# A change to a kernel

A Trainium2 kernel in raw Bass. Each change is traced through the code before it is run; then its result is given, and at the end why.

## The inputs

From the reference program:

~~~python
kernel_name = 'mk_gnn_resnorm_d2_gnn_r8_2a0757'
~~~

The reference program's inputs, by name, type and shape:

~~~text
x: float32 [12500, 128]
src: int32 [200000]
dst: int32 [200000]
edge_attr_128: float32 [200000, 128]
L0_gnn_W_l: float32 [128, 128]
L0_gnn_W_r: float32 [128, 128]
L0_gnn_att: float32 [4, 32]
L0_gnn_bias: float32 [128]
L0_gnn_ln_gamma: float32 [128]
L0_gnn_ln_beta: float32 [128]
L1_gnn_W1: float32 [128, 128]
L1_gnn_b1: float32 [128]
L1_gnn_W2: float32 [128, 128]
L1_gnn_b2: float32 [128]
~~~

## The kernel

This version passes the check below. Parts that the changes do not touch are left out, as marked.

~~~python
from contextlib import ExitStack
import concourse.bass as bass
from concourse import mybir
F32 = mybir.dt.float32
I32 = mybir.dt.int32
ALU = mybir.AluOpType
ACT = mybir.ActivationFunctionType
AX = mybir.AxisListType
P = 128
D = 128
H = 4
C = D // H
T = 8
G = P * T
U = 4
UP = 10
R = 5
HC = C + 1
WC = H * HC + H
NA = 48
DW = D + H
PITCH = 144
BIG = 2.0 ** 112
GAT_SLOPE, MLP_SLOPE, EPS = 0.2, 0.01, 1e-5
SOFT_LINKS = 5
EXTRA = 0
LAST = 2
REAL = 12500
SPAN = 2 * P
LAG = 1
BACK = 3
AHEAD = 1
class Group:
    def __init__(self, j, c, u=U):
        self.j, self.c, self.u = j, c, u
    def __add__(self, n):
        return Group(self.j, self.c + n, self.u)
    def times(self, a, b=0):
        return a * self.c + b if self.j is None else self.j * (self.u * a) + (a * self.c + b)
    def use(self, a, b, ring=U):
        at = a * (self.c // ring) + b
        return at if self.j is None else self.j * (a * (self.u // ring)) + at
    def at_least(self, n):
        return self.j is not None or self.c >= n
# ... lines 45 to 54 left out
def sweep(eng, groups, step, ends=None, layer=0, back=1):
# ... lines 56 to 67 left out
def walk(eng, tag, groups, step, back, extra=0, wants=()):
# ... lines 69 to 95 left out
def wait_alone(eng, waits, sem, value):
    eng.wait_ge(sem, value)
    eng.sem_inc(waits, 1)
class Chain:
    def __init__(self, eng, sem):
        self.eng, self.sem, self.base, self.n = eng, sem, 0, 0
    def at(self, base, n=0):
        self.base, self.n = base, n
    def mark(self, ins):
        self.n += 1
        ins.then_inc(self.sem, 1)
    def link(self, ins):
        self.mark(ins)
        self.eng.wait_ge(self.sem, self.base + self.n)
def build(nc, a, out, edges, groups, blocks):
# ... lines 111 to 116 left out
    with ctx:
# ... lines 118 to 123 left out
        sums_table = nc.dram_tensor("sums_table", (nodes + P, WC), F32, kind="Internal").ap()
        e_table = nc.dram_tensor("e_table", (nodes, H), F32, kind="Internal").ap()
        x1_table = nc.dram_tensor("x1_table", (nodes, D), F32, kind="Internal").ap()
        rows = [sb(f"rows{s}", [P, T, PITCH]) for s in range(U)]
        ident = sb("ident", [P, P])
# ... lines 129 to 138 left out
        bias, gamma, beta, b2 = (sb(n, [P, D]) for n in ("bias", "gamma", "beta", "b2"))
# ... lines 140 to 150 left out
        spots = groups // U + LAST
        homes = sb("homes", [1, spots + 2], I32)
# ... lines 153 to 167 left out
        logits, fwd, run = (sb(n, [P, H * T]) for n in ("logits", "fwd", "run"))
# ... lines 169 to 194 left out
        pool_waits, pe_waits, v_waits, sp_waits, act_waits = (
            nc.alloc_semaphore(n) for n in ("pool_waits", "pe_waits", "v_waits", "sp_waits", "act_waits"))
        sems = {}
        def S(name):
            if name not in sems:
                sems[name] = nc.alloc_semaphore(name)
            return sems[name]
        def end_phase(*kept):
            ending = [n for n in sems if n not in kept]
            nc.clear_and_free_semaphores([sems[n] for n in ending])
            nc.all_engine_barrier()
            for n in ending:
                del sems[n]
# ... lines 208 to 228 left out
        def heads_of(t):
            return t.rearrange("p b (h c) -> p b h c", h=H)
        def two(t):
            return t[:, :].unsqueeze(1).to_broadcast([P, 2, D])
# ... lines 233 to 237 left out
                def load(q):
                    if q.at_least(2 * R):
                        sp.wait_ge(S("x_taken"), q.times(1, 1 - 2 * R))
                    s = q.c % (2 * R)
                    sp.dma_start(ring_x[s], x_pair[q.times(1)]).then_inc(S(f"x_in{s}"), 16)
# ... lines 243 to 256 left out
            def _(pool):
                pool.memset(ident[:, :], 0.0).then_inc(S("ident0"), 1)
                pool.wait_ge(S("ident0"), 1)
                pool.affine_select(out=ident[:, :], in_=ident[:, :], compare_op=ALU.not_equal, fill=1.0,
                                   base=0, pattern=[[-1, P]], channel_multiplier=1).then_inc(S("ident_ready"), 1)
                pool.iota(iota_i[:, :], pattern=[[1, P]], base=0, channel_multiplier=0).then_inc(S("iota_ready"), 1)
                pool.iota(ids_i[:, :], pattern=[[P, blocks]], base=0, channel_multiplier=1)\
                    .then_inc(S("iota_ready"), 1)
                def add_linear(q):
                    pool.wait_ge(S("self_summed"), q.times(1, 1))
                    e_of = e_self_pair[:, q.times(1)]
                    pool.tensor_tensor(e_of, e_of, ring_w[q.c % R][:, :, D:DW], ALU.add).then_inc(S("e_made"), 1)
                node_loop(pool, pairs, [(add_linear, 0)])
# ... lines 270 to 340 left out
                def link(ins):
                    nonlocal done
                    done += 1
                    ins.then_inc(S("node_chain"), 1)
                    v.wait_ge(S("node_chain"), done)
# ... lines 346 to 416 left out
        SET = 1864
        room = sums[:, :, :].rearrange("p b k -> p (b k)")
        msets = room[:, 3 * groups * T:3 * groups * T + (1 + LAST) * SET].rearrange("p (f w) -> p f w", w=SET)
        at_x, at_xl, at_sums, at_pair, at_tmp, at_stat = 0, 256, 520, 792, 808, 816
        at_agg, at_self, at_norm, at_out = 840, 1096, 1352, 1608
        def piece(k, at, width=2 * D):
            return msets[:, k, at:at + width]
        def in_two(t):
            return t.rearrange("p (b d) -> p b d", b=2)
        def sums_of(k0, k1):
            return msets[:, k0:k1, at_sums:at_sums + 2 * WC].rearrange("p f (b k) -> p f b k", b=2)
        def pair_of_weights(k0, k1):
            return msets[:, k0:k1, at_pair:at_pair + 4 * H].rearrange("p f (k b) -> p f k b", k=2)
        flat_h = [t[:, :, :].rearrange("p t d -> p (t d)") for t in ph]
        sum_bank = [flat_h[1][:, 0:2 * D], flat_h[1][:, 0:2 * D], flat_h[0][:, 0:2 * D], pT1[:, 0:2 * D]]
        out_of_bank = [flat_h[1][:, 512:512 + 2 * D], flat_h[1][:, 512:512 + 2 * D], flat_h[0][:, 512:512 + 2 * D], pT2[:, 0:2 * D]]
        def at_rows(table, eng, start, width):
            at = eng.snap(start, min_val=0, max_val=nodes - SPAN)
            return bass.AP(table.tensor, at * width, [[2 * width, P], [1, 2 * width]])
        def load_rows(eng, start, k, landed):
            for at, table, width in ((at_x, a["x"], D), (at_xl, xl_table, DW), (at_pair + 2 * H, e_table, H)):
                eng.dma_start(piece(k, at, 2 * width), at_rows(table, eng, start, width)).then_inc(S(landed), 16)
        def stats_at(k0, k1):
            return msets[:, k0:k1, at_stat:at_stat + 24].rearrange("p f (b s) -> p f b s", b=2)
        def merge_phase(g):
# ... lines 442 to 460 stand in the diff
            sp.dma_start(dst_near[s][:, :], bass.AP(a["dst"].tensor, g.times(G), [[T, P], [1, T + 2]]))\
              .then_inc(S(f"near_in0{s}"), 16)
            sp.dma_start(dst_row[s][:, 0:G + 2], bass.AP(a["dst"].tensor, g.times(G), [[0, P], [1, G + 2]]))\
# ... lines 464 to 469 left out
        with nc.Block() as block:
            @block.sync
            def _(sp):
                base, n, n_more, home = (sp.alloc_register(r) for r in ("sp_base", "sp_n", "sp_n_more", "sp_home"))
# ... lines 474 to 477 left out
                def step(g, near):
                    if g.j is None and g.c >= groups:
                        return
                    if merge_phase(g) == 3:
# ... lines 482 to 484 left out
                        wait_alone(sp, sp_waits, S("m_residual"), m.times(1, 1))
# ... lines 486 to 488 left out
                    span = near(g)
# ... lines 490 to 500 left out
                last_homes = [sp.alloc_register(f"sp_home{k}") for k in range(LAST)]
# ... lines 502 to 509 left out
            def _(pool):
                with pool.Fori(0, groups // U) as j:
                    for s in range(U):
                        wait_alone(pool, pool_waits, S(f"src_in0{s}"), j * 16 + 16)
                        wait_alone(pool, pool_waits, S(f"rows_free0{s}"), j + 1)
                        for t in range(T):
                            pool.indirect_dma_start(rows[s][:, t, 0:DW], None, xl_table[:, :],
                                                    bass.IndirectOffsetOnAxis(ap=src_idx[s][:, t:t + 1], axis=0))\
                                .then_inc(S(f"gathered0{s}"), 16)
            @block.tensor
            def _(pe):
# ... lines 521 to 528 left out
                pe.sem_inc(S("m_residual"), 1)
# ... lines 530 to 556 left out
                def attend(g):
# ... lines 558 to 560 left out
                    for t in range(T):
                        if t % 4 == 0:
                            pe.wait_ge(S("relu_ready"), g.times(2, 1 + t // 4))
                        ins = pe.matmul(out_t[:, t, :], relu_h[0][:, t, :], att_heads[:, :], start=(t == 0), stop=(t == T - 1))
# ... lines 565 to 569 left out
                def sum_up(g, span):
                    w = wmsg[g.c % 2]
                    def visit(k):
                        pe.reg_add(n_win, n_win, 1)
                        for t in range(T):
                            ins = pe.matmul(pA[k][:, 0:WC], edge_of[k][:, t, :], w[:, t, :],
                                            start=(t == 0), stop=(t == T - 1))
                        return ins
                    def further():
                        pe.reg_add(n_sum, n_sum, 1)
                        wait_alone(pe, pe_waits, S("edge_more_made"), count(n_sum))
                        visit(1).then_inc(S("edge_more_used"), 1)
                        wait_alone(pe, pe_waits, S("edge_more_used"), count(n_sum) + 1)
                        pe.sem_inc(S("summed"), 1)
                        wait_alone(pe, pe_waits, S("win_ready"), count(n_win))
                    further_windows(pe, n, span, further)
                    pe.wait_ge(S("edge_of_made"), g.times(1, 1))
                    ins = visit(0)
                    if not (g.j is None and g.c + 2 >= groups):
                        ins = turn_pens(g + 2)
                    ins.then_inc(S("summed"), 1)
                def pick_last(g):
# ... lines 592 to 612 stand in the diff
                def step(g, near):
                    more = not (g.j is None and g.c >= groups)
                    beyond = not (g.j is None and g.c + 1 >= groups)
# ... lines 616 to 622 left out
                    if more:
# ... lines 624 to 626 left out
                        pe.transpose(pT1[0:H, P:2 * P], run_h[:, :, 0], ident[:, :]).then_inc(S("ends_across"), 1)
                    if beyond:
                        targets(g + 1, near(g + 1))
                    if more:
                        wait_alone(pe, pe_waits, S("carry_ready"), g.times(1, 1))
# ... lines 632 to 642 left out
                    if g.at_least(1):
                        pick_last(g + -1)
# ... lines 645 to 660 stand in the diff
                act.reg_mov(n_win, 0)
                act.reg_mov(n_out, 0)
                count = lambda r: act.snap(r, min_val=1, max_val=1 << 20)
                home = act.alloc_register("act_home")
                act.sem_inc(S("x1_out"), 16)
# ... lines 666 to 704 stand in the diff
                   .then_inc(S("win_out"), 16)
                def relu(g):
                    for half, k in enumerate(range(0, T, 4)):
                        h = ph[0][:, k:k + 4, :]
                        act.wait_ge(S("h_ready"), g.times(2, half + 1))
                        act.activation(relu_h[0][:, k:k + 4, :], h, ACT.Relu, scale=1.0 - GAT_SLOPE)\
# ... lines 711 to 714 left out
                def keep(g, span, between):
                    def visit(k):
                        act.reg_add(n_win, n_win, 1)
                        act.reg_add(n_out, n_out, 16)
                        act.wait_ge(S("summed"), count(n_win))
                        act.wait_ge(S("win_out"), count(n_out))
                        act.activation(win[:, :], pA[k][:, 0:WC], ACT.Copy).then_inc(S("win_ready"), 1)
                        if k == 0 and not (g.j is None and g.c + 2 >= groups):
                            take_pens()
                        if merge_phase(g + 1) == 1:
                            wait_alone(act, act_waits, S("m_sums_in"), merge_of(g + 1).times(16, 16))
                        act.wait_ge(S("win_ready"), count(n_win))
                        at = act.snap(node, min_val=0, max_val=nodes - 1)
# ... lines 728 to 754 left out
                def node_one_hot(g):
                    of = node_of[g.c % 2][:, :]
                    act.wait_ge(S("distance_made"), g.times(1, 1))
                    act.activation(of, of, ACT.Relu, scale=-1.0, bias=one[:, :]).then_inc(S("node_of_made"), 1)
                def step(g, near):
# ... lines 760 to 776 left out
                    def exp_now():
                        if not (g.j is None and g.c >= groups):
                            exponentials(g)
# ... lines 780 to 788 stand in the diff
                        exp_now()
                        act.wait_ge(S("first_turned"), 2)
# ... lines 791 to 793 left out
                        enlarge(g + 2)
                    if merge_phase(g) == 4:
# ... lines 796 to 835 stand in the diff
                    "v_n", "v_n_hide", "v_n_hide_link", "v_n_sum", "v_n_sum_link"))
                for r in (n_hide, n_hide_link, n_sum, n_sum_link):
                    v.reg_mov(r, 0)
                count = lambda r: v.snap(r, min_val=1, max_val=1 << 20)
                for s in range(U):
                    v.sem_inc(S(f"rows_free0{s}"), 1)
                v.sem_inc(S("dst_taken0"), U)
                v.sem_inc(S("src_taken0"), U)
# ... lines 844 to 851 left out
                def further_one_hots(g, span):
                    s = g.c % U
                    first, ids = first_node[:, s:s + 1], dst_row[s][:, 1:1 + G].rearrange("n (p t) -> n p t", t=T)
                    def further():
                        v.reg_add(n_hide, n_hide, 1)
                        wait_alone(v, v_waits, S("node_of_made"), g.times(1, 1))
                        wait_alone(v, v_waits, S("node_more_used"), count(n_hide))
                        v.tensor_scalar(first, first, float(P), None, ALU.add).then_inc(S("more_chain"), 1)
# ... lines 860 to 909 left out
                def edge_one_hot(g, span):
# ... lines 911 to 914 left out
                    one_hot = lambda k: v.tensor_tensor(edge_of[k][:, :, :], dst_rel[:, :].unsqueeze(2).to_broadcast([P, T, P]),
                                                        near_row.unsqueeze(1).to_broadcast([P, T, P]), ALU.is_equal)
                    def further():
                        v.reg_add(n_sum, n_sum, 1)
                        wait_alone(v, v_waits, S("edge_more_used"), count(n_sum))
                        one_hot(1).then_inc(S("edge_more_made"), 1)
                        wait_alone(v, v_waits, S("edge_more_made"), count(n_sum))
                        v.tensor_scalar(dst_rel[:, :], dst_rel[:, :], -float(P), None, ALU.add)\
                         .then_inc(S("rel_chain"), 1)
                        wait_alone(v, v_waits, S("rel_chain"), count(n_sum))
                    further_windows(v, n, span, further)
                    one_hot(0).then_inc(S("edge_of_made"), 1)
                def shift(g):
# ... lines 928 to 935 left out
                    v.tensor_tensor(w[:, :, H * HC:WC], top[:, :, :].rearrange("p h t -> p t h"),
                                    is_last[g.c % 2][:, :].unsqueeze(2).to_broadcast([P, T, H]), ALU.mult)
                    v.tensor_tensor(shifted[:, :, T], from_f[:, :, 0], top[:, :, 0], ALU.subtract)
                    v.tensor_tensor(shifted[:, :, 0:T], by_head(logit), top[:, :, :], ALU.subtract)\
                     .then_inc(S("shifted_ready"), 1)
# ... lines 941 to 1038 stand in the diff
                def step(g, near):
                    last = g + -1
                    more = not (g.j is None and g.c >= groups)
# ... lines 1042 to 1074 left out
                    if phase == 1:
                        merge_weigh(m, 0, 1)
                    if phase == 2:
                        merge_root(m, 0, 1, "m_a")
# ... lines 1079 to 1092 stand in the diff
                        links[0] += 1
# ... lines 1094 to 1114 stand in the diff
        rel_all = rooms[:, 2 * groups * T:3 * groups * T].rearrange("p (g t) -> p g t", t=T)
        by_tile = [t[:, :].rearrange("p (t n) -> p t n", t=T) for t in node_of]
        edge_buf = [edge_of[0][:, :, :], edge_of[1][:, :, :], by_tile[0], by_tile[1]]
# ... lines 1118 to 1126 left out
        left = starts[:, windows:windows + 2]
        def in_range(g, n):
            return g.j is not None or 0 <= g.c < n
        with nc.Block() as block:
            @block.sync
            def _(sp):
                sp.dma_start(dst_all, bass.AP(a["dst"].tensor, 1, [[T, P], [G, groups], [1, T]])).then_inc(S("dsts_in"), 16)
                def rows_of(start):
                    at = sp.snap(start, min_val=0, max_val=nodes - P)
                    return bass.AP(x1_table.tensor, at * D, [[D, P], [1, D]])
                def load(g, parts=P):
                    s = g.c % U
                    sp.wait_ge(S("neigh_summed"), g.times(1, 1))
                    if g.at_least(BACK):
                        sp.dma_start(src_idx[s][:, :], bass.AP(a["src"].tensor, g.times(G), [[T, P], [1, T]]))\
                          .then_inc(S(f"src_in1{s}"), 16)
                    src = bass.AP(a["edge_attr"].tensor, g.times(G * D), [[T * D, parts], [1, T * D]])
                    sp.dma_start(attr[s][0:parts].rearrange("p t d -> p (t d)"), src).then_inc(S(f"attr_in{s}"), 16)
# ... lines 1145 to 1158 left out
            def _(pool):
                with pool.Fori(0, groups // U) as j:
                    for s in range(U):
                        wait_alone(pool, pool_waits, S(f"src_in1{s}"), j * 16 + 16)
                        for t in range(T):
                            pool.indirect_dma_start(rows[s][:, t, 0:D], None, x1_table[:, :],
                                                    bass.IndirectOffsetOnAxis(ap=src_idx[s][:, t:t + 1], axis=0))\
                                .then_inc(S(f"gathered1{s}"), 16)
            @block.tensor
            def _(pe):
# ... lines 1169 to 1171 left out
                def visit(bank, s, one_hot):
                    for k, m in enumerate((attr[s], rows[s][:, :, 0:D])):
                        for t in range(T):
                            ins = pe.matmul(bank, m[:, t, :], one_hot[:, t, :], start=(k == 0 and t == 0),
# ... lines 1176 to 1377 left out
    groups = -(-edges // (U * G)) * U
# ... lines 1379 to 1387 left out
    for name, of in (("W_l", "L0_gnn_W_l"), ("W_r", "L0_gnn_W_r"), ("bias", "L0_gnn_bias"), ("gamma", "L0_gnn_ln_gamma"),
                     ("beta", "L0_gnn_ln_beta"), ("W1", "L1_gnn_W1"), ("b1", "L1_gnn_b1"), ("W2", "L1_gnn_W2"),
                     ("b2", "L1_gnn_b2")):
# ... lines 1391 to 1398 left out
~~~

## The check

Each version is built for the chip and then run in the instruction-level simulator with its race detector on. The run must end, and the outputs must be finite and agree with the reference within bounds. A version can fail by a data race, a semaphore race, a deadlock, NaN or inf, wrong values, a read of memory that it has not written, or a refusal by the build. The simulator fills memory that was never written with NaN and refuses most reads of bytes that still belong to an earlier tile.

## Change 1, to the kernel above

~~~diff
--- before.py
+++ after.py
@@ -442,19 +442,104 @@
             return 0 if not g.at_least(1) else (g.c - 1) % U + 1
         def merge_of(g):
             return Group(g.j, (g.c - 1) // U, 1)
-        final = Group(None, groups // U, 1)
+        act_last = []
         neigh_t = xr[:, :, :].rearrange("p b d -> p (b d)")
         clear = -(-((blocks + 1) * P) // (groups // U))
-        def left_over(eng, tag, body, left, size):
-            span = [eng.alloc_register(f"{tag}_start"), eng.alloc_register(f"{tag}_count")]
+        def left_over(eng, tag, body, left, size, span=None):
             n, n16 = eng.alloc_register(f"{tag}_n"), eng.alloc_register(f"{tag}_n16")
-            eng.load(span, left)
+            if span is None:
+                span = [eng.alloc_register(f"{tag}_start"), eng.alloc_register(f"{tag}_count")]
+                eng.load(span, left)
             eng.reg_mov(n16, 16)
             def one_window():
                 body(span[0], lambda: eng.snap(n, min_val=1, max_val=1 << 20), lambda: eng.snap(n16, min_val=1, max_val=1 << 20))
                 eng.reg_add(span[0], span[0], size)
                 eng.reg_add(n16, n16, 16)
             further_windows(eng, n, span, one_window)
+        def add_up(pe, bank, parts):
+            for k, part in enumerate(parts):
+                ins = pe.matmul(bank, ident[:, :], part, start=(k == 0), stop=(k == len(parts) - 1))
+            return ins
+        def combine(pe, k):
+            return add_up(pe, in_two(sum_bank[k]), [in_two(piece(k, at_x)), two(bias), in_two(piece(k, at_agg)),
+                                                in_two(piece(k, at_self))])
+        def residual(pe, k):
+            return add_up(pe, in_two(out_of_bank[k]), [in_two(piece(k, at_x)), two(beta), in_two(piece(k, at_norm))])
+        def load_sums(act, start, k, landed):
+            act.dma_start(piece(k, at_sums, 2 * WC), at_rows(sums_table, act, start, WC)).then_inc(S(landed), 16)
+        def raise_pair(act, k0, k1):
+            both = msets[:, k0:k1, at_pair:at_pair + 4 * H]
+            return act.activation(both, both, ACT.Exp)
+        def scaled(act, k, of, bank):
+            st = piece(k, at_stat, 24).rearrange("p (b s) -> p b s", b=2)
+            for b in range(2):
+                ins = act.activation(in_two(of)[:, b, :], in_two(bank)[:, b, :], ACT.Identity,
+                                     bias=st[:, b, 10:11], scale=st[:, b, 9:10])
+            return ins
+        def guess(act, k0, k1, tag, n):
+            st = stats_at(k0, k1)
+            act.wait_ge(S(f"{tag}_var_eps"), n)
+            act.activation(st[:, :, :, 11], st[:, :, :, 8], ACT.Ln).then_inc(S(f"{tag}_log"), 1)
+            act.wait_ge(S(f"{tag}_log"), n)
+            act.activation(st[:, :, :, 9], st[:, :, :, 11], ACT.Exp, scale=-0.5).then_inc(S(f"{tag}_guess"), 1)
+        def weights_in(v, k0, k1, link):
+            su, pair = sums_of(k0, k1), pair_of_weights(k0, k1)
+            n = k1 - k0
+            den = su[:, :, :, 0:H * HC].rearrange("p f b (h k) -> p f b h k", k=HC)[:, :, :, :, C]
+            by_node = lambda t: t.rearrange("p f (b h) -> p f b h", b=2)
+            tmp, own, self_ = msets[:, k0:k1, at_tmp:at_tmp + 2 * H], pair[:, :, 0, :], pair[:, :, 1, :]
+            link(v.tensor_scalar(by_node(tmp), den, 0.0, -BIG, ALU.is_le, ALU.mult))
+            link(v.tensor_tensor(by_node(own), su[:, :, :, H * HC:WC], by_node(tmp), ALU.add))
+            link(v.tensor_tensor(tmp, own, self_, ALU.max))
+            return v.tensor_tensor(pair, pair, tmp.unsqueeze(2).to_broadcast([P, n, 2, 2 * H]), ALU.subtract)
+        def weights_out(v, k0, k1, link):
+            su, pair = sums_of(k0, k1), pair_of_weights(k0, k1)
+            n = k1 - k0
+            den = su[:, :, :, 0:H * HC].rearrange("p f b (h k) -> p f b h k", k=HC)[:, :, :, :, C]
+            by_node = lambda t: t.rearrange("p f (b h) -> p f b h", b=2)
+            tmp, own, self_ = msets[:, k0:k1, at_tmp:at_tmp + 2 * H], pair[:, :, 0, :], pair[:, :, 1, :]
+            link(v.tensor_tensor(by_node(tmp), den, by_node(own), ALU.mult))
+            link(v.tensor_tensor(tmp, tmp, self_, ALU.add))
+            link(v.reciprocal(tmp, tmp))
+            link(v.tensor_tensor(pair, pair, tmp.unsqueeze(2).to_broadcast([P, n, 2, 2 * H]), ALU.mult))
+        def weighted(v, k):
+            pair = pair_of_weights(k, k + 1)
+            spread = lambda i: pair[:, 0, i, :].rearrange("p (b h) -> p b h", b=2).unsqueeze(3).to_broadcast([P, 2, H, C])
+            num = sums_of(k, k + 1)[:, 0, :, 0:H * HC].rearrange("p b (h k) -> p b h k", k=HC)[:, :, :, 0:C]
+            v.tensor_tensor(heads_of(in_two(piece(k, at_agg))), num, spread(0), ALU.mult)
+            own = piece(k, at_xl, 2 * DW).rearrange("p (b d) -> p b d", b=2)[:, :, 0:D]
+            return v.tensor_tensor(heads_of(in_two(piece(k, at_self))), heads_of(own), spread(1), ALU.mult)
+        def stats_of(v, k, bank):
+            st = piece(k, at_stat, 24).rearrange("p (b s) -> p b s", b=2)
+            for b in range(2):
+                ins = v.bn_stats(st[:, b, 0:6], in_two(bank)[:, b, :])
+            return ins
+        def variances(v, k0, k1, tag, n):
+            wait_alone(v, v_waits, S(f"{tag}_stats"), n)
+            for k in range(k0, k1):
+                st = piece(k, at_stat, 24).rearrange("p (b s) -> p b s", b=2)
+                for b in range(2):
+                    ins = v.bn_aggr(st[:, b, 6:8], st[:, b, 0:6])
+            ins.then_inc(S(f"{tag}_var"), 1)
+            st = stats_at(k0, k1)
+            v.wait_ge(S(f"{tag}_var"), n)
+            v.tensor_scalar(st[:, :, :, 8], st[:, :, :, 7], EPS, None, ALU.add).then_inc(S(f"{tag}_var_eps"), 1)
+        def statistics(v, k, bank, tag, n):
+            stats_of(v, k, bank).then_inc(S(f"{tag}_stats"), 1)
+            variances(v, k, k + 1, tag, n)
+        def refine(v, k0, k1, tag, n):
+            st = stats_at(k0, k1)
+            guess, square = st[:, :, :, 9], st[:, :, :, 11]
+            v.wait_ge(S(f"{tag}_guess"), n)
+            v.tensor_tensor(square, guess, guess, ALU.mult).then_inc(S(f"{tag}_square"), 1)
+            v.wait_ge(S(f"{tag}_square"), n)
+            v.scalar_tensor_tensor(square, square, -0.5, st[:, :, :, 8], ALU.mult, ALU.mult).then_inc(S(f"{tag}_error"), 1)
+            v.wait_ge(S(f"{tag}_error"), n)
+            v.scalar_tensor_tensor(guess, square, 1.5, guess, ALU.add, ALU.mult).then_inc(S(f"{tag}_root"), 1)
+            v.wait_ge(S(f"{tag}_root"), n)
+            return v.scalar_tensor_tensor(st[:, :, :, 10], st[:, :, :, 6], -1.0, guess, ALU.mult, ALU.mult)
+        def by_gamma(v, k):
+            return v.tensor_tensor(in_two(piece(k, at_norm)), in_two(sum_bank[k]), two(gamma), ALU.mult)
         def load_group(sp, g):
             s = g.c % U
             sp.wait_ge(S("dst_taken0"), g.times(1, 1))
@@ -592,21 +677,12 @@
                     wait_alone(pe, pe_waits, S("win_ready"), count(n_win))
                     pe.matmul(pick, last_node[:, g.c % U:g.c % U + 1], win[:, :], start=True, stop=True)\
                       .then_inc(S("picked"), 1)
-                def add_up(bank, parts):
-                    for k, part in enumerate(parts):
-                        ins = pe.matmul(bank, ident[:, :], part, start=(k == 0), stop=(k == len(parts) - 1))
-                    return ins
-                def combine(k):
-                    return add_up(in_two(sum_bank[k]), [in_two(piece(k, at_x)), two(bias), in_two(piece(k, at_agg)),
-                                                        in_two(piece(k, at_self))])
-                def residual(k):
-                    return add_up(in_two(out_of_bank[k]), [in_two(piece(k, at_x)), two(beta), in_two(piece(k, at_norm))])
-                def merge_combine(m, k, f=0):
-                    pe.wait_ge(S("m_agg"), m.times(1, 1 + f))
-                    combine(k).then_inc(S("m_added"), 1)
-                def merge_residual(m, k, f=0):
-                    pe.wait_ge(S("m_gamma"), m.times(1, 1 + f))
-                    residual(k).then_inc(S("m_residual"), 1)
+                def merge_combine(m, k):
+                    pe.wait_ge(S("m_agg"), m.times(1, 1))
+                    combine(pe, k).then_inc(S("m_added"), 1)
+                def merge_residual(m, k):
+                    pe.wait_ge(S("m_gamma"), m.times(1, 1))
+                    residual(pe, k).then_inc(S("m_residual"), 1)
                 for _ in range(24):
                     pe.matmul(pA[0][:, 0:P], ident[:, :], ident[:, :], start=True, stop=True)
                 pe.matmul(pA[1][:, 256:512], ident[:, :], w_lr[:, 0:256], start=True, stop=True)
@@ -645,16 +721,6 @@
                     if merge_phase(g) == 3:
                         merge_residual(merge_of(g), 0)
                 sweep(pe, groups, step, spans)
-                for f in range(LAST):
-                    merge_combine(final, 1 + f, f)
-                for f in range(LAST):
-                    merge_residual(final, 1 + f, f)
-                def rest_products(start, n, n16):
-                    wait_alone(pe, pe_waits, S("rest_agg"), n())
-                    combine(0).then_inc(S("rest_added"), 1)
-                    wait_alone(pe, pe_waits, S("rest_gamma"), n())
-                    residual(0).then_inc(S("rest_residual"), 1)
-                left_over(pe, "pe0l", rest_products, homes[:, spots:spots + 2], SPAN)
             @block.scalar
             def _(act):
                 n, n_win, n_out, node = (act.alloc_register(r) for r in ("act_n", "act_n_win", "act_n_out", "act_node"))
@@ -666,39 +732,22 @@
                 act.load([home], homes[0:1, 0:1])
                 act.dma_start(e_table.rearrange("(q p b) h -> p q (b h)", p=P, b=2),
                               e_self[:, :, :].rearrange("p (q b) h -> p q (b h)", b=2)).then_inc(S("e_out"), 16)
-                def load_sums(start, k, landed):
-                    act.dma_start(piece(k, at_sums, 2 * WC), at_rows(sums_table, act, start, WC)).then_inc(S(landed), 16)
                 def merge_load(m):
                     wait_alone(act, act_waits, S("win_out"), count(n_out) + 16)
-                    load_sums(home, 0, "m_sums_in")
+                    load_sums(act, home, 0, "m_sums_in")
                 def next_home(m):
                     act.load([home], homes[0:1, bass.ds(m.times(1, 1), 1)])
-                def raise_pair(k0, k1):
-                    both = msets[:, k0:k1, at_pair:at_pair + 4 * H]
-                    return act.activation(both, both, ACT.Exp)
                 def merge_exp(m, k0, k1):
                     act.wait_ge(S("m_exp_in"), m.times(1, 1))
-                    raise_pair(k0, k1).then_inc(S("m_exp"), 1)
-                def scaled(k, of, bank):
-                    st = piece(k, at_stat, 24).rearrange("p (b s) -> p b s", b=2)
-                    for b in range(2):
-                        ins = act.activation(in_two(of)[:, b, :], in_two(bank)[:, b, :], ACT.Identity,
-                                             bias=st[:, b, 10:11], scale=st[:, b, 9:10])
-                    return ins
-                def guess(k0, k1, tag, n):
-                    st = stats_at(k0, k1)
-                    act.wait_ge(S(f"{tag}_var_eps"), n)
-                    act.activation(st[:, :, :, 11], st[:, :, :, 8], ACT.Ln).then_inc(S(f"{tag}_log"), 1)
-                    act.wait_ge(S(f"{tag}_log"), n)
-                    act.activation(st[:, :, :, 9], st[:, :, :, 11], ACT.Exp, scale=-0.5).then_inc(S(f"{tag}_guess"), 1)
+                    raise_pair(act, k0, k1).then_inc(S("m_exp"), 1)
                 def merge_scale(m, k):
                     act.wait_ge(S("m_a_offset"), m.times(1, 1))
-                    scaled(k, sum_bank[k], sum_bank[k]).then_inc(S("m_a_normed"), 1)
-                def merge_out(m, k, start, f=0):
+                    scaled(act, k, sum_bank[k], sum_bank[k]).then_inc(S("m_a_normed"), 1)
+                def merge_out(m, k, start):
                     act.wait_ge(S("m_b_offset"), m.times(1, 1))
-                    act.wait_ge(S("x1_out"), m.times(16, 16 + 16 * f))
-                    scaled(k, piece(k, at_out), out_of_bank[k]).then_inc(S("m_b_normed"), 1)
-                    wait_alone(act, act_waits, S("m_b_normed"), m.times(1, 1 + f))
+                    act.wait_ge(S("x1_out"), m.times(16, 16))
+                    scaled(act, k, piece(k, at_out), out_of_bank[k]).then_inc(S("m_b_normed"), 1)
+                    wait_alone(act, act_waits, S("m_b_normed"), m.times(1, 1))
                     act.dma_start(at_rows(x1_table, act, start, D), piece(k, at_out)).then_inc(S("x1_out"), 16)
                 zeros = bass.AP(sums_table.tensor, 0, [[WC, P], [P * WC, blocks + 1], [1, WC]])
                 act.dma_start(zeros, win[:, :].unsqueeze(1).to_broadcast([P, blocks + 1, WC]))\
@@ -780,9 +829,9 @@
                         if merge_phase(g) == 1:
                             merge_exp(merge_of(g), 0, 1)
                         if merge_phase(g) == 2:
-                            guess(0, 1, "m_a", merge_of(g).times(1, 1))
+                            guess(act, 0, 1, "m_a", merge_of(g).times(1, 1))
                         if merge_phase(g) == 4:
-                            guess(0, 1, "m_b", merge_of(g).times(1, 1))
+                            guess(act, 0, 1, "m_b", merge_of(g).times(1, 1))
                     if g.at_least(1):
                         keep(g + -1, near(g + -1), exp_now)
                     else:
@@ -796,40 +845,12 @@
                         merge_out(merge_of(g), 0, home)
                         next_home(merge_of(g))
                 sweep(act, groups, step, spans)
-                last_homes = [act.alloc_register(f"act_home{k}") for k in range(LAST)]
+                last_homes = act_last[:] = [act.alloc_register(f"act_home{k}") for k in range(LAST)]
                 act.load(last_homes, homes[0:1, spots - LAST:spots])
                 act.reg_add(n_out, n_out, 16)
                 wait_alone(act, act_waits, S("win_out"), count(n_out))
                 for f in range(LAST):
-                    load_sums(last_homes[f], 1 + f, "m_sums_in")
-                merge_exp(final, 1, 1 + LAST)
-                guess(1, 1 + LAST, "m_a", final.times(1, 1))
-                for f in range(LAST):
-                    merge_scale(final, 1 + f)
-                guess(1, 1 + LAST, "m_b", final.times(1, 1))
-                for f in range(LAST):
-                    merge_out(final, 1 + f, last_homes[f], f)
-                wait_alone(act, act_waits, S("x1_out"), 16 * spots + 16)
-                n64 = act.alloc_register("act_n64")
-                act.reg_mov(n64, 64)
-                def rest_scales(start, n, n16):
-                    load_rows(act, start, 0, "rest_rows_in")
-                    load_sums(start, 0, "rest_rows_in")
-                    wait_alone(act, act_waits, S("rest_rows_in"), act.snap(n64, min_val=64, max_val=1 << 20))
-                    act.reg_add(n64, n64, 64)
-                    act.sem_inc(S("rest_ready"), 1)
-                    wait_alone(act, act_waits, S("rest_exp_in"), n())
-                    raise_pair(0, 1).then_inc(S("rest_exp"), 1)
-                    guess(0, 1, "rest_a", n())
-                    wait_alone(act, act_waits, S("rest_a_offset"), n())
-                    scaled(0, sum_bank[0], sum_bank[0]).then_inc(S("rest_a_normed"), 1)
-                    guess(0, 1, "rest_b", n())
-                    wait_alone(act, act_waits, S("rest_b_offset"), n())
-                    scaled(0, piece(0, at_out), out_of_bank[0]).then_inc(S("rest_b_normed"), 1)
-                    wait_alone(act, act_waits, S("rest_b_normed"), n())
-                    act.dma_start(at_rows(x1_table, act, start, D), piece(0, at_out)).then_inc(S("rest_out"), 16)
-                    wait_alone(act, act_waits, S("rest_out"), n16())
-                left_over(act, "act0l", rest_scales, homes[:, spots:spots + 2], SPAN)
+                    load_sums(act, last_homes[f], 1 + f, "last_sums_in")
             @block.vector
             def _(v):
                 n, n_hide, n_hide_link, n_sum, n_sum_link = (v.alloc_register(r) for r in (
@@ -941,98 +962,28 @@
                     wait_alone(v, v_waits, S("shifted_ready"), g.times(1, 1))
                     assert soft.n == SOFT_LINKS
                 merging = Chain(v, S("merge_chain"))
-                def weights_in(k0, k1, link):
-                    su, pair = sums_of(k0, k1), pair_of_weights(k0, k1)
-                    n = k1 - k0
-                    den = su[:, :, :, 0:H * HC].rearrange("p f b (h k) -> p f b h k", k=HC)[:, :, :, :, C]
-                    by_node = lambda t: t.rearrange("p f (b h) -> p f b h", b=2)
-                    tmp, own, self_ = msets[:, k0:k1, at_tmp:at_tmp + 2 * H], pair[:, :, 0, :], pair[:, :, 1, :]
-                    link(v.tensor_scalar(by_node(tmp), den, 0.0, -BIG, ALU.is_le, ALU.mult))
-                    link(v.tensor_tensor(by_node(own), su[:, :, :, H * HC:WC], by_node(tmp), ALU.add))
-                    link(v.tensor_tensor(tmp, own, self_, ALU.max))
-                    return v.tensor_tensor(pair, pair, tmp.unsqueeze(2).to_broadcast([P, n, 2, 2 * H]), ALU.subtract)
-                def weights_out(k0, k1, link):
-                    su, pair = sums_of(k0, k1), pair_of_weights(k0, k1)
-                    n = k1 - k0
-                    den = su[:, :, :, 0:H * HC].rearrange("p f b (h k) -> p f b h k", k=HC)[:, :, :, :, C]
-                    by_node = lambda t: t.rearrange("p f (b h) -> p f b h", b=2)
-                    tmp, own, self_ = msets[:, k0:k1, at_tmp:at_tmp + 2 * H], pair[:, :, 0, :], pair[:, :, 1, :]
-                    link(v.tensor_tensor(by_node(tmp), den, by_node(own), ALU.mult))
-                    link(v.tensor_tensor(tmp, tmp, self_, ALU.add))
-                    link(v.reciprocal(tmp, tmp))
-                    link(v.tensor_tensor(pair, pair, tmp.unsqueeze(2).to_broadcast([P, n, 2, 2 * H]), ALU.mult))
-                def weighted(k):
-                    pair = pair_of_weights(k, k + 1)
-                    spread = lambda i: pair[:, 0, i, :].rearrange("p (b h) -> p b h", b=2).unsqueeze(3).to_broadcast([P, 2, H, C])
-                    num = sums_of(k, k + 1)[:, 0, :, 0:H * HC].rearrange("p b (h k) -> p b h k", k=HC)[:, :, :, 0:C]
-                    v.tensor_tensor(heads_of(in_two(piece(k, at_agg))), num, spread(0), ALU.mult)
-                    own = piece(k, at_xl, 2 * DW).rearrange("p (b d) -> p b d", b=2)[:, :, 0:D]
-                    return v.tensor_tensor(heads_of(in_two(piece(k, at_self))), heads_of(own), spread(1), ALU.mult)
-                def stats_of(k, bank):
-                    st = piece(k, at_stat, 24).rearrange("p (b s) -> p b s", b=2)
-                    for b in range(2):
-                        ins = v.bn_stats(st[:, b, 0:6], in_two(bank)[:, b, :])
-                    return ins
-                def variances(k0, k1, tag, n):
-                    wait_alone(v, v_waits, S(f"{tag}_stats"), n)
-                    for k in range(k0, k1):
-                        st = piece(k, at_stat, 24).rearrange("p (b s) -> p b s", b=2)
-                        for b in range(2):
-                            ins = v.bn_aggr(st[:, b, 6:8], st[:, b, 0:6])
-                    ins.then_inc(S(f"{tag}_var"), 1)
-                    st = stats_at(k0, k1)
-                    v.wait_ge(S(f"{tag}_var"), n)
-                    v.tensor_scalar(st[:, :, :, 8], st[:, :, :, 7], EPS, None, ALU.add).then_inc(S(f"{tag}_var_eps"), 1)
-                def statistics(k, bank, tag, n):
-                    stats_of(k, bank).then_inc(S(f"{tag}_stats"), 1)
-                    variances(k, k + 1, tag, n)
-                def refine(k0, k1, tag, n):
-                    st = stats_at(k0, k1)
-                    guess, square = st[:, :, :, 9], st[:, :, :, 11]
-                    v.wait_ge(S(f"{tag}_guess"), n)
-                    v.tensor_tensor(square, guess, guess, ALU.mult).then_inc(S(f"{tag}_square"), 1)
-                    v.wait_ge(S(f"{tag}_square"), n)
-                    v.scalar_tensor_tensor(square, square, -0.5, st[:, :, :, 8], ALU.mult, ALU.mult).then_inc(S(f"{tag}_error"), 1)
-                    v.wait_ge(S(f"{tag}_error"), n)
-                    v.scalar_tensor_tensor(guess, square, 1.5, guess, ALU.add, ALU.mult).then_inc(S(f"{tag}_root"), 1)
-                    v.wait_ge(S(f"{tag}_root"), n)
-                    return v.scalar_tensor_tensor(st[:, :, :, 10], st[:, :, :, 6], -1.0, guess, ALU.mult, ALU.mult)
-                def by_gamma(k):
-                    return v.tensor_tensor(in_two(piece(k, at_norm)), in_two(sum_bank[k]), two(gamma), ALU.mult)
                 def merge_in(m, k0, k1):
                     merging.at(m.times(7))
-                    if k0 == 0:
-                        wait_alone(v, v_waits, S("m_rows_in"), m.times(48, 48))
-                    else:
-                        v.wait_ge(S("last_rows_in"), 48 * LAST)
+                    wait_alone(v, v_waits, S("m_rows_in"), m.times(48, 48))
                     v.wait_ge(S("m_sums_in"), m.times(16, 16 * (k1 - k0)))
-                    weights_in(k0, k1, merging.link).then_inc(S("m_exp_in"), 1)
+                    weights_in(v, k0, k1, merging.link).then_inc(S("m_exp_in"), 1)
                 def merge_weigh(m, k0, k1):
                     merging.at(m.times(7), 3)
                     v.wait_ge(S("m_exp"), m.times(1, 1))
-                    weights_out(k0, k1, merging.link)
+                    weights_out(v, k0, k1, merging.link)
                     for k in range(k0, k1):
-                        weighted(k).then_inc(S("m_agg"), 1)
+                        weighted(v, k).then_inc(S("m_agg"), 1)
                 def merge_stats(m, k, tag):
                     if tag == "m_a":
                         v.wait_ge(S("m_added"), m.times(1, 1))
                     else:
                         v.wait_ge(S("m_residual"), m.times(1, 2))
-                    statistics(k, sum_bank[k] if tag == "m_a" else out_of_bank[k], tag, m.times(1, 1))
+                    statistics(v, k, sum_bank[k] if tag == "m_a" else out_of_bank[k], tag, m.times(1, 1))
                 def merge_root(m, k0, k1, tag):
-                    refine(k0, k1, tag, m.times(1, 1)).then_inc(S(f"{tag}_offset"), 1)
-                def last_stats(tag):
-                    for f in range(LAST):
-                        if tag == "m_a":
-                            v.wait_ge(S("m_added"), final.times(1, 1 + f))
-                        else:
-                            v.wait_ge(S("m_residual"), final.times(1, 2 + f))
-                        ins = stats_of(1 + f, sum_bank[1 + f] if tag == "m_a" else out_of_bank[1 + f])
-                    ins.then_inc(S(f"{tag}_stats"), 1)
-                    variances(1, 1 + LAST, tag, final.times(1, 1))
-                def merge_gamma(m, k, f=0):
-                    v.wait_ge(S("m_a_normed"), m.times(1, 1 + f))
-                    by_gamma(k).then_inc(S("m_gamma"), 1)
+                    refine(v, k0, k1, tag, m.times(1, 1)).then_inc(S(f"{tag}_offset"), 1)
+                def merge_gamma(m, k):
+                    v.wait_ge(S("m_a_normed"), m.times(1, 1))
+                    by_gamma(v, k).then_inc(S("m_gamma"), 1)
                 def clear_neighbours(m):
                     n = (blocks + 1) * P - m.c * clear if m.j is None else clear
                     v.tensor_copy(neigh_t[:, bass.ds(m.times(clear), min(n, clear))], zero[:, :].to_broadcast([P, min(n, clear)]))
@@ -1079,14 +1030,98 @@
                     if phase == 4:
                         merge_root(m, 0, 1, "m_b")
                 sweep(v, groups, step, spans)
-                merge_in(final, 1, 1 + LAST)
-                merge_weigh(final, 1, 1 + LAST)
-                last_stats("m_a")
-                merge_root(final, 1, 1 + LAST, "m_a")
+                v.wait_ge(S("last_rows_in"), 48 * LAST)
                 for f in range(LAST):
-                    merge_gamma(final, 1 + f, f)
-                last_stats("m_b")
-                merge_root(final, 1, 1 + LAST, "m_b")
+                    v.tensor_tensor(in_two(piece(1 + f, at_norm)), in_two(piece(1 + f, at_x)), two(bias), ALU.add)
+                for f in range(LAST):
+                    v.tensor_tensor(in_two(piece(1 + f, at_out)), in_two(piece(1 + f, at_x)), two(beta), ALU.add)
+        end_phase("last_rows_in", "last_sums_in", "x1_out", *[f"src_in1{s}" for s in range(BACK)])
+        def of_last(at):
+            return msets[:, 1:1 + LAST, at:at + 2 * D]
+        def last_pieces():
+            return [(1 + f, b) for f in range(LAST) for b in range(2)]
+        def stat_of(k, b):
+            return piece(k, at_stat, 24).rearrange("p (b s) -> p b s", b=2)[:, b, :]
+        def row_of(k, at, b):
+            return in_two(piece(k, at))[:, b, :]
+        with nc.Block() as block:
+            @block.tensor
+            def _(pe):
+                def rest_products(start, n, n16):
+                    wait_alone(pe, pe_waits, S("rest_agg"), n())
+                    combine(pe, 0).then_inc(S("rest_added"), 1)
+                    wait_alone(pe, pe_waits, S("rest_gamma"), n())
+                    residual(pe, 0).then_inc(S("rest_residual"), 1)
+                left_over(pe, "pe0l", rest_products, homes[:, spots:spots + 2], SPAN)
+            @block.scalar
+            def _(act):
+                span = [act.alloc_register(f"act0l_{n}") for n in ("start", "count")]
+                act.load(span, homes[:, spots:spots + 2])
+                act.wait_ge(S("last_exp_in"), 1)
+                raise_pair(act, 1, 1 + LAST).then_inc(S("last_exp"), 1)
+                guess(act, 1, 1 + LAST, "last_a", 1)
+                guess(act, 1, 1 + LAST, "last_b", 1)
+                for f in range(LAST):
+                    wait_alone(act, act_waits, S("last_made"), 1 + f)
+                    act.dma_start(at_rows(x1_table, act, act_last[f], D), piece(1 + f, at_out)).then_inc(S("x1_out"), 16)
+                wait_alone(act, act_waits, S("x1_out"), 16 * spots + 16)
+                n64 = act.alloc_register("act_n64")
+                act.reg_mov(n64, 64)
+                def rest_scales(start, n, n16):
+                    load_rows(act, start, 0, "rest_rows_in")
+                    load_sums(act, start, 0, "rest_rows_in")
+                    wait_alone(act, act_waits, S("rest_rows_in"), act.snap(n64, min_val=64, max_val=1 << 20))
+                    act.reg_add(n64, n64, 64)
+                    act.sem_inc(S("rest_ready"), 1)
+                    wait_alone(act, act_waits, S("rest_exp_in"), n())
+                    raise_pair(act, 0, 1).then_inc(S("rest_exp"), 1)
+                    guess(act, 0, 1, "rest_a", n())
+                    wait_alone(act, act_waits, S("rest_a_offset"), n())
+                    scaled(act, 0, sum_bank[0], sum_bank[0]).then_inc(S("rest_a_normed"), 1)
+                    guess(act, 0, 1, "rest_b", n())
+                    wait_alone(act, act_waits, S("rest_b_offset"), n())
+                    scaled(act, 0, piece(0, at_out), out_of_bank[0]).then_inc(S("rest_b_normed"), 1)
+                    wait_alone(act, act_waits, S("rest_b_normed"), n())
+                    act.dma_start(at_rows(x1_table, act, start, D), piece(0, at_out)).then_inc(S("rest_out"), 16)
+                    wait_alone(act, act_waits, S("rest_out"), n16())
+                left_over(act, "act0l", rest_scales, homes[:, spots:spots + 2], SPAN, span)
+            @block.vector
+            def _(v):
+                last = Chain(v, S("last_chain"))
+                def inverse_root(tag, after):
+                    for k, b in last_pieces():
+                        ins = v.bn_stats(stat_of(k, b)[:, 0:6], row_of(k, after, b))
+                    ins.then_inc(S(f"{tag}_stats"), 1)
+                    variances(v, 1, 1 + LAST, tag, 1)
+                    st = stats_at(1, 1 + LAST)
+                    v.wait_ge(S(f"{tag}_guess"), 1)
+                    last.link(v.tensor_tensor(st[:, :, :, 11], st[:, :, :, 9], st[:, :, :, 9], ALU.mult))
+                    last.link(v.scalar_tensor_tensor(st[:, :, :, 11], st[:, :, :, 11], -0.5, st[:, :, :, 8], ALU.mult, ALU.mult))
+                    last.link(v.scalar_tensor_tensor(st[:, :, :, 9], st[:, :, :, 11], 1.5, st[:, :, :, 9], ALU.add, ALU.mult))
+                v.wait_ge(S("last_sums_in"), 16 * LAST)
+                weights_in(v, 1, 1 + LAST, last.link).then_inc(S("last_exp_in"), 1)
+                v.wait_ge(S("last_exp"), 1)
+                weights_out(v, 1, 1 + LAST, last.link)
+                for k in range(1, LAST):
+                    weighted(v, k)
+                last.link(weighted(v, LAST))
+                last.link(v.tensor_tensor(of_last(at_agg), of_last(at_agg), of_last(at_self), ALU.add))
+                last.link(v.tensor_tensor(of_last(at_agg), of_last(at_agg), of_last(at_norm), ALU.add))
+                inverse_root("last_a", at_agg)
+                for k, b in last_pieces():
+                    ins = v.scalar_tensor_tensor(row_of(k, at_self, b), row_of(k, at_agg, b), stat_of(k, b)[:, 6:7],
+                                                 gamma[:, :], ALU.subtract, ALU.mult)
+                last.link(ins)
+                for k, b in last_pieces():
+                    ins = v.scalar_tensor_tensor(row_of(k, at_agg, b), row_of(k, at_self, b), stat_of(k, b)[:, 9:10],
+                                                 row_of(k, at_out, b), ALU.mult, ALU.add)
+                last.link(ins)
+                inverse_root("last_b", at_agg)
+                for k, b in last_pieces():
+                    ins = v.tensor_scalar(row_of(k, at_out, b), row_of(k, at_agg, b), stat_of(k, b)[:, 6:7],
+                                          stat_of(k, b)[:, 9:10], ALU.subtract, ALU.mult)
+                    if b == 1:
+                        ins.then_inc(S("last_made"), 1)
                 def rest_steps(start, n, n16):
                     links = [0]
                     def link(ins):
@@ -1094,21 +1129,20 @@
                         ins.then_inc(S(f"rest_link{links[0]}"), 1)
                         wait_alone(v, v_waits, S(f"rest_link{links[0]}"), n())
                     wait_alone(v, v_waits, S("rest_ready"), n())
-                    link(weights_in(0, 1, link))
+                    link(weights_in(v, 0, 1, link))
                     v.sem_inc(S("rest_exp_in"), 1)
                     wait_alone(v, v_waits, S("rest_exp"), n())
-                    weights_out(0, 1, link)
-                    weighted(0).then_inc(S("rest_agg"), 1)
+                    weights_out(v, 0, 1, link)
+                    weighted(v, 0).then_inc(S("rest_agg"), 1)
                     wait_alone(v, v_waits, S("rest_added"), n())
-                    statistics(0, sum_bank[0], "rest_a", n())
-                    refine(0, 1, "rest_a", n()).then_inc(S("rest_a_offset"), 1)
+                    statistics(v, 0, sum_bank[0], "rest_a", n())
+                    refine(v, 0, 1, "rest_a", n()).then_inc(S("rest_a_offset"), 1)
                     wait_alone(v, v_waits, S("rest_a_normed"), n())
-                    by_gamma(0).then_inc(S("rest_gamma"), 1)
+                    by_gamma(v, 0).then_inc(S("rest_gamma"), 1)
                     wait_alone(v, v_waits, S("rest_residual"), n())
-                    statistics(0, out_of_bank[0], "rest_b", n())
-                    refine(0, 1, "rest_b", n()).then_inc(S("rest_b_offset"), 1)
+                    statistics(v, 0, out_of_bank[0], "rest_b", n())
+                    refine(v, 0, 1, "rest_b", n()).then_inc(S("rest_b_offset"), 1)
                 left_over(v, "v0l", rest_steps, homes[:, spots:spots + 2], SPAN)
-        end_phase(*[f"src_in1{s}" for s in range(BACK)])
         stat = [sb(f"stat{s}", [P, 2, 12]) for s in range(R)]
         rooms = room
         dst_all = rooms[:, groups * T:2 * groups * T].bitcast(I32).rearrange("p (g t) -> p g t", t=T)
~~~

### Trace

1. The diff in order.
- Helpers (`add_up`, `combine`, `residual`, `load_sums`, `raise_pair`, `scaled`, `guess`, `weights_in`, `weights_out`, `weighted`, `stats_of`, `variances`, `statistics`, `refine`, `by_gamma`) move to outer scope with the engine as an argument. `final` becomes `act_last = []`, and `left_over` gains `span=None`.
- PE block 0: `merge_combine` and `merge_residual` lose `f`; the final products and `rest_products` leave the block.
- Act block 0: the final merge and `rest_scales` leave. The last two sums loads count on `last_sums_in`.
- Vector block 0: `merge_in` is only for set 0. The tail waits `last_rows_in` and writes `at_norm` and `at_out` of sets 1 and 2.
- A new `end_phase` keeps `last_rows_in`, `last_sums_in`, `x1_out` and the `src_in1` names.
- A new block holds the last merge on vector and act and the rest loops on PE, act and vector.
- The old `end_phase` after the rest loops goes away.

2. Helpers. Each moved body has the same operands, and every printed call passes its engine. `guess` as a local AP inside `refine` shadows only there. For act, `left_over` gets `span`, loaded in the new block by `act.load(span, homes[:, spots:spots + 2])`. PE and vector leave `span` as None and load their own. Register names remain distinct.

3. Do the loop merges still balance? `merge_phase` is `(c-1) % 4 + 1` and `merge_of` is `(c-1)//4`. Trips c=1..4 are merge 0, and c=groups-3..groups are merge groups/4-1, with c=groups reached by the sweep's `back=1`. Each adds 16 to `m_sums_in` and 48 to `m_rows_in`. The last loads no longer add to `m_sums_in`, and the wait for set 0 stays `m.times(16, 16*(1-0))`. The loop balances.

4. Tail of vector block 0. `v.wait_ge(S("last_rows_in"), 48 * LAST)` needs 96: three DMAs of 16 for two sets, the value formerly waited. Then x+bias goes to columns 1352..1607 and x+beta to 1608..1863 of sets 1 and 2; SET is 1864, so both fit. The x columns 0..255 come from those DMAs. `bias` and `beta` were constants already used by PE in this phase. Nothing on act or PE touches these columns in block 0 now that the final merge is gone.

5. Are DMAs in flight across the clear? `last_sums_in` is kept, so the two sums loads may land afterwards. `x1_out` is kept, so the final loop store may also land afterwards. `win_out` is cleared, but act first waits `count(n_out)` after `act.reg_add(n_out, n_out, 16)`. `last_rows_in` is already full. `m_rows_in` and `m_sums_in` were waited by vector in each merge. The kept set matches what can still increment.

6. Sums loads read `sums_table` after the `win_out` wait, and vector in the new block waits `last_sums_in` 32, the sum of two DMAs of 16. The Trainium skill's DMA page says only a full increment shows that data landed; both DMAs must be full to reach 32, so an intermediate mix cannot pass.

7. Attention weights, new block. `weights_in` links three steps and increments `last_exp_in` to 1. Act waits 1, exponentiates pairs of sets 1 and 2 and increments `last_exp`; vector waits 1. `weights_out` links four more. `range(1, LAST)` is k=1; `last.link(weighted(v, 2))` covers k=2. `Chain` base is 0 and n counts 3, 7, 8, then the two adds at 9 and 10. All values are fresh on `last_chain`.

8. Arithmetic. The adds give agg+self+(x+bias), the four terms of `combine`. After `inverse_root`, (agg-mean)*gamma goes to `at_self`, then times rstd plus (x+beta) to `at_agg`: the same as `by_gamma` then `residual`. Finally `tensor_scalar` gives (agg-mean)*rstd, which is what `scaled` produced with offset -mean*rstd. Newton's step is guess*(1.5-0.5*var*guess²), unchanged. Values agree up to rounding.

9. Same-engine hazards; the skill's vector page warns that consecutive DVE ops do not make read-after-write safe. bn_stats ends with `last_a_stats`, waited in `variances`; bn_aggr ends with `last_a_var`, waited; var_eps goes to act. Act writes slots 11 and 9, and vector waits `last_a_guess`. Three Newton ops are linked. Each four-piece loop links its final instruction before the next loop reads. In `last_b`, slots 0..8 are overwritten after the linked readers, and act's slots 9 and 11 are rewritten only after `last_b_var_eps`. Operands are fp32 SBUF and both pointer scalars are fp32, so legality closes.

10. Output. `last_made` becomes 1 after k=1, b=1 and 2 after k=2, b=1. Act waits 1 then 2 before each DMA of `piece(1+f, at_out)`, whose producers precede the increment. `x1_out` starts at 16, with groups/4 loop stores plus 2, so `16 * spots + 16` is the exact total.

11. Can stores to `x1_table` overlap unordered? The removed `act.wait_ge(S("x1_out"), m.times(16, 16 + 16 * f))` made each last store follow all earlier ones. Now the two last stores are not ordered with each other; the DMA page says order on one queue is no completion order. SBUF sources are separate (sets 0, 1, 2). DRAM destinations are start addresses in `homes`, whose filling is left out. Overlap there would be a race on DRAM; the printed lines do not show any, only that starts are clamped at `nodes - SPAN`. This remains open.

12. Rest loops. Act passes the total `x1_out` wait before loading set 0, then `rest_ready` releases vector. `rest_agg` releases PE, and the chain `rest_added`, `rest_a_*`, `rest_gamma`, `rest_residual`, `rest_b_*` is as before. PE and vector reach their loops independently, but every first access waits on this chain. No cycle appears.

13. The missing trailing `end_phase`. Layer 1 begins by writing `dst_all` into `rooms`, and Pool gathers from `x1_table`. Without the explicit barrier the order rests on leaving `nc.Block()`. `end_phase` issues its clear before its own `all_engine_barrier()`, directly after a Block, which is consistent only with engines having met at the Block's end. Act reaches that end after `x1_out` and any `rest_out` are full. The uncleared names `last_*` and `rest_*` appear in no printed layer 1 line, and the `src_in1` counts survive as before.

14. Weighing. Counts, values and same-engine orders close. The riskiest new access is the pair of last `x1_table` stores; their final wait `16 * spots + 16` protects every later reader, while mutual overlap depends on unseen `homes`. The forecast is a pass, with a DRAM data race as the main alternative.

Verdict before the run: it passes the check (chance of passing: 60 in 100).

### Result

The version failed with a data race.

~~~text
RaceCondition: Single-core race (core 0)
WRITE(x1_table) without proper synchronization with prior op WRITE(x1_table) that updates x1_out to 816, but this WRITE only waited on x1_out >= 800. Both are SDMA packets (numbered per (queue, engine) ring, over the whole run, in the order their producers registered them): prior is packets on HWDGE queue of Activation (qActDynamicHW) engines 0,1,2,3,4,5,6,7,8,9,10,11,12,13,14,15 (#314 on engine 0); current is packets on HWDGE queue of Activation (qActDynamicHW) engines 0,1,2,3,4,5,6,7,8,9,10,11,12,13,14,15 (#315 on engine 0): the two DMAs spray these bytes over their engines differently (or t [cut]
Prior Instruction I-4751 : ACT DMACopy out=[dt.float32@x1_table_set:R[Activation_tmp_4749][[256, 128], [1, 256]], R64[Activation_bcreg1_lo:Activation_bcreg1_hi]] in=[dt.float32@sums_set+8176:[[13600, 128], [1, 256]], R64[Activation_bcreg1_lo:Activation_bcreg1_hi]] queue=qActDynamicHW mode=Copy oob_is_err=True cce_op=AluOpType.bypass single_packet=False ant_dge_precooked=True  update:S[x1_out]+=16
Current Instruction I-4760 : ACT DMACopy out=[dt.float32@x1_table_set:R[Activation_tmp_4758][[256, 128], [1, 256]], R64[Activation_bcreg1_lo:Activation_bcreg1_hi]] in=[dt.float32@sums_set+10040:[[13600, 128], [1, 256]], R64[Activation_bcreg1_lo:Activation_bcreg1_hi]] queue=qActDynamicHW mode=Copy oob_is_err=True cce_op=AluOpType.bypass single_packet=False ant_dge_precooked=True  update:S[x1_out]+=16
~~~

## Why change 1 failed

Another version passed the same check. Against the failing version:

~~~diff
--- before.py
+++ after.py
@@ -1063,6 +1063,7 @@
                 guess(act, 1, 1 + LAST, "last_b", 1)
                 for f in range(LAST):
                     wait_alone(act, act_waits, S("last_made"), 1 + f)
+                    wait_alone(act, act_waits, S("x1_out"), 16 * (spots - LAST + 1 + f))
                     act.dma_start(at_rows(x1_table, act, act_last[f], D), piece(1 + f, at_out)).then_inc(S("x1_out"), 16)
                 wait_alone(act, act_waits, S("x1_out"), 16 * spots + 16)
                 n64 = act.alloc_register("act_n64")
~~~

The rule, from the message: two writes of the same `x1_table` bytes need a wait between them. The sources of I-4751 and I-4760, 8176 and 10040, differ by 1864, which is `SET`, so they are the `at_out` pieces of sets 1 and 2: the two stores in `for f in range(LAST)`. From 8176 - 1864 - 1608 = 4704 = `3 * groups * T` follow `groups` 196 and `spots` 51. `x1_out` starts at 16, 49 loop stores bring it to 800, and set 1's store to 816. The only wait between the stores is `last_made`, which counts vector work; set 2's store can go out while set 1's is in flight.

In the repair, `16 * (spots - LAST + 1 + f)` is 800, then 816. Each store follows all earlier ones, which cures the fault. The old `merge_out` with `final` (c = 49) waited for the same 800 and 816.

The skill's DMA page likewise says that an earlier DMA need not have finished writing when a later one completes, so a chip may write in either order. Whether wrong data results is unclear: both sums loads follow the same `win_out` wait, so shared rows likely carry equal values. Not run.

The trace in hindsight. Step 11 found the pair and the removed `act.wait_ge(S("x1_out"), m.times(16, 16 + 16 * f))`, then set it aside: "the printed lines do not show any, only that starts are clamped". Step 14 turned that open question into a pass, assuming disjoint destinations. The printed code pointed the other way: starts are runtime registers from `homes`, each store spans `SPAN` = 256 rows, and the old code spent a wait of 16 more per `f` precisely to order these stores. Nothing in the change replaced it. Step 14's remark about later readers is true but does not bear on writer against writer.

The message credits the second store with a wait for 800. The printed loop wait reaches only 784 (16 + 16 * 48), so where 800 comes from is not shown; the message names only the pair of last stores. The repair's 800 orders the loop store as well.

To carry over. When a rewrite drops a per-store completion wait on DMAs into one DRAM table at runtime offsets, treat the stores as overlapping unless printed code proves them disjoint; one wait for the total afterwards orders readers, not the stores among themselves.
